# A change to a kernel

A Trainium2 kernel in raw Bass. Each change is traced through the code before it is run; then its result is given, and at the end why.

## The inputs

From the reference program:

~~~python
kernel_name = 'mk_cond_seq_d2_seqx_r8_9f6b7b'
~~~

The reference program's inputs, by name, type and shape:

~~~text
x: float32 [128, 32, 128]
cond_1024: float32 [128, 128]
L0_cond_Wqkv: float32 [128, 384]
L0_cond_bqkv: float32 [384]
L0_cond_Wproj: float32 [128, 128]
L0_cond_bproj: float32 [128]
L0_cond_W1: float32 [128, 512]
L0_cond_b1: float32 [512]
L0_cond_W2: float32 [512, 128]
L0_cond_b2: float32 [128]
L0_cond_Wt: float32 [128, 768]
L0_cond_bt: float32 [768]
L0_cond_g1: float32 [128]
L0_cond_be1: float32 [128]
L0_cond_g2: float32 [128]
L0_cond_be2: float32 [128]
L1_cond_norm1_w: float32 [128]
L1_cond_film1_w: float32 [128, 256]
L1_cond_film1_b: float32 [256]
L1_cond_q_w: float32 [128, 128]
L1_cond_q_b: float32 [128]
L1_cond_k_w: float32 [128, 128]
L1_cond_k_b: float32 [128]
L1_cond_v_w: float32 [128, 128]
L1_cond_v_b: float32 [128]
L1_cond_proj_w: float32 [128, 128]
L1_cond_proj_b: float32 [128]
L1_cond_norm2_w: float32 [128]
L1_cond_film2_w: float32 [128, 256]
L1_cond_film2_b: float32 [256]
L1_cond_mlp_w1: float32 [128, 512]
L1_cond_mlp_b1: float32 [512]
L1_cond_mlp_w2: float32 [512, 128]
L1_cond_mlp_b2: float32 [128]
~~~

## The kernel

This version passes the check below. Parts that the changes do not touch are left out, as marked.

~~~python
from contextlib import ExitStack
import concourse.bass as bass
from concourse import mybir
F32 = mybir.dt.float32
ALU = mybir.AluOpType
ACT = mybir.ActivationFunctionType
AX_X = mybir.AxisListType.X
P = 128
D = 128
NB = 128
L = 32
H, HD = 16, 8
FF = 512
NC = FF // P
TB = P // L
NT = NB * L // P
TG = 4
NG = NT // TG
GB = TG * TB
GN = TG * P
HQ = 4
VW = HD + 1
OW = H * VW
SCALE0 = HD ** -0.5
SCALE1 = D ** -0.5
OFF_BLOCK = -1.0e30
W_NAMES = [("Wt", 6 * D), ("film1", 2 * D), ("film2", 2 * D), ("Wproj", D), ("v1", D), ("proj1", D),
           ("Wqkv", 3 * D), ("W1_0", FF), ("W2_0", FF), ("q1", D), ("k1", D), ("W1_1", FF), ("W2_1", FF)]
W_AT, W_ALL = {}, 0
# ... lines 30 to 32 left out
C_NAMES = [("bt", 6), ("g1", 1), ("be1", 1), ("g2", 1), ("be2", 1), ("bq", 1), ("bk", 1), ("bv", 1), ("b1_0", NC),
           ("n1", 1), ("n2", 1), ("f1b", 2), ("f2b", 2), ("q1b", 1), ("k1b", 1), ("v1b", 1), ("b1_1", NC)]
C_AT, C_ALL = {}, 0
# ... lines 36 to 38 left out
R_NAMES = ["gate0", "gate1", "bproj0", "b2_0", "bproj1", "b2_1"]
def build(nc, x, cond, weights, columns, rows, out):
    with ExitStack() as ctx:
        def sb(name, shape):
            return ctx.enter_context(nc.sbuf_tensor(name, shape, F32))
        def sem(name):
            return ctx.enter_context(nc.semaphore(name))
        gates_d = nc.dram_tensor("gates_scratch", [NB, 2 * D], F32, kind="Internal").ap()
        values_d = nc.dram_tensor("values_scratch", [2, GN, OW], F32, kind="Internal").ap()
        X = sb("X", [P, NT, D])
        gate = sb("gate", [P, NT, 2 * D])
        W = sb("W", [P, W_ALL])
# ... lines 51 to 54 left out
        A, B = sb("A", [D, 4 * NB]), sb("B", [D, 4 * NB])
        t_mul, one_plus = sb("t_mul", [D, NB]), sb("one_plus", [D, 8])
        gate_b = sb("gate_b", [NB, 2 * D])
        vT, wvp, bcol = sb("vT", [D, D]), sb("wvp", [D, D]), sb("bcol", [D, 2, D])
        q_bias, k_bias, r_sums, r_mask = sb("q_bias", [D, 1]), sb("k_bias", [D, HQ]), sb("r_sums", [D, H]), sb("r_mask", [D, HQ])
        ident, mask, minus_half = (
            sb("ident", [P, P]), sb("mask", [P, P]), sb("minus_half", [P, TG]))
        kind = sb("kind", [P, 3, 4 * NG])
        stats, mv = sb("stats", [P, TG, 6]), sb("mv", [P, TG, 2])
        v_sb, mk, rstd, shift = (sb(n, [P, 2, TG]) for n in ("v_sb", "mk", "rstd", "shift"))
# ... lines 65 to 67 left out
        Qs = sb("Qs", [P, 2, GN])
        Vs = sb("Vs", [P, 2, TG * OW])
        Qx = sb("Qx", [P, 2, GB, HQ, L])
        Kx = sb("Kx", [P, 2, HQ, GN])
# ... lines 72 to 74 left out
        Ss, St = sb("Ss", [P, 2, GN]), sb("St", [P, 2, GN])
        PT = sb("PT", [P, TG, GN])
        rden, On, OTs = sb("rden", [P, 2, 2 * H]), sb("On", [P, 2, GN]), sb("OTs", [P, 2, GN])
        xg, yG, gb = sb("xg", [P, 2, GN]), sb("yG", [P, GN]), sb("gb", [P, GN])
        max1, nmax1 = sb("max1", [P, TG]), sb("nmax1", [P, 2, TG])
        den1, rden1 = sb("den1", [P, 2, TG]), sb("rden1", [P, TG])
        gT = Qx[:, :, :, :, :].rearrange("p v (n b) a t -> p v n (b a t)", n=NC)
        bank = [ctx.enter_context(nc.psum_tensor(f"bank{i}", [P, 512], F32)) for i in range(8)]
        hT_ps, y_ps = bank[0], bank[1]
# ... lines 84 to 92 left out
        stats_done, mv_done, v_ready, rstd_ready = sem("stats_done"), sem("mv_done"), sem("v_ready"), sem("rstd_ready")
        pool_chain, dve_chain = sem("pool_chain"), sem("dve_chain")
        xhat_ready, hT_ready, hA_ready, h_ready = (
            sem(n) for n in ("xhat_ready", "hT_ready", "hA_ready", "h_ready"))
        gb_ready, xg_ready, y_ready, y_used, x_updated = (
            sem(n) for n in ("gb_ready", "xg_ready", "y_ready", "y_used", "x_updated"))
# ... lines 99 to 105 left out
            sem(n) for n in ("s_ready", "smax_ready", "st_ready", "pt_ready", "pv_done"))
        s_used = [sem(f"s_used{i}") for i in range(2)]
        rden_ready, o_used, ot_ready, ot_moved = (sem(n) for n in ("rden_ready", "o_used", "ot_ready", "ot_moved"))
        qkv1_ready, qkv1_moved, s1_ready, s1_masked, max1_ready, sm1_ready, p1_ready, p1T_ready, p1T_moved, rden1_ready = (
            sem(n) for n in ("qkv1_ready", "qkv1_moved", "s1_ready", "s1_masked", "max1_ready", "sm1_ready", "p1_ready", "p1T_ready",
                             "p1T_moved", "rden1_ready"))
        u_ready, g_ready = sem("u_ready"), sem("g_ready")
        out_done = sem("out_done")
        def w(name, i=0, n=D):
            at = W_AT[name][0] + i * n
            return W[:, at:at + n]
        def c(name, i=0):
            at = C_AT[name][0] + i
            return col[:, at:at + 1]
        def r(name):
            return row[:, R_NAMES.index(name), :]
        def by_tile(ap):
            return ap.rearrange("p (t d) -> p t d", t=TG)
        def by_seq(ap):
            return ap.rearrange("p (b t) -> p b t", t=L)
        def wait(eng, s, n):
            if not isinstance(n, int) or n > 0:
                eng.wait_ge(s, n)
        def group_steps(eng, step, first=1, turns=3):
            for g in range(first):
                step(g, g % 2)
            with eng.Fori(0, turns) as i:
                step(i * 2 + first, first % 2)
                step(i * 2 + first + 1, (first + 1) % 2)
            for g in range(first + 2 * turns, NG):
                step(g, g % 2)
        def known(g, low, high):
            return not isinstance(g, int) or low <= g < high
        def x_group(gg):
            if isinstance(gg, int):
                g = gg % NG
                return slice(g * TG, (g + 1) * TG)
            return bass.ds(((gg) % NG) * TG, TG)
        def x_tile(gg, t):
            if isinstance(gg, int):
                return slice((gg % NG) * TG + t, (gg % NG) * TG + t + 1)
            return bass.ds((gg % NG) * TG + t, 1)
        def seqs(gg):
            if isinstance(gg, int):
                return slice(gg * GB, (gg + 1) * GB)
            return bass.ds(gg * GB, GB)
        def one(gg):
            return slice(gg, gg + 1) if isinstance(gg, int) else bass.ds(gg, 1)
        block = ctx.enter_context(nc.Block())
        @block.sync
        def _(sp):
# ... lines 157 to 207 left out
            for half in range(2):
                sp.wait_ge(x_updated, 4 * NG + 1 + half)
                tiles = slice(NT - TG + 2 * half, NT - TG + 2 * half + 2)
                sp.dma_start(ov[:, tiles, :], X[:, tiles, :]).then_inc(out_done, 16)
            sp.wait_ge(out_done, 16 * (NG + 1))
        @block.gpsimd
        def _(pool):
            pool.memset(ident[:, :], 0.0)
            pool.memset(minus_half[:, :], -0.5).then_inc(pool_chain, 1)
            pool.wait_ge(pool_chain, 1)
            pool.affine_select(out=ident[:, :], in_=ident[:, :], compare_op=ALU.not_equal, fill=1.0, base=0,
                               pattern=[[-1, P]], channel_multiplier=1).then_inc(consts_ready, 1)
            def power(gg, p):
                pool.wait_ge(v_ready, gg + 1)
                wait(pool, xhat_ready, gg - 1)
                pool.tensor_tensor(rstd[:, p, :], v_sb[:, p, :], minus_half[:, :], ALU.pow).then_inc(pool_chain, 1)
                pool.wait_ge(pool_chain, gg + 2)
                pool.tensor_tensor(shift[:, p, :], mk[:, p, :], rstd[:, p, :], ALU.mult).then_inc(rstd_ready, 1)
            def add_shift(gg, p, phase=0, g=-1):
                pool.wait_ge(hA_ready, gg + 1)
                if phase == 0:
                    wait(pool, qkv_ready, 3 * (g + 1))
                elif phase == 2:
                    pool.wait_ge(qkv1_ready, 3 * (g + 1))
                else:
                    pool.wait_ge(u_ready, NC * ((phase // 2) * NG + g + 1))
                pool.tensor_tensor(by_seq(h[:, p, :]), by_seq(hA[:, p, :]),
                                   B[:, seqs(gg)].unsqueeze(2).broadcast_to([P, GB, L]), ALU.add).then_inc(h_ready, 1)
# ... lines 236 to 241 left out
            def keep(phase, g, p):
                gg = phase * NG + g
                bias = r(["bproj0", "b2_0", "bproj1", "b2_1"][phase]).unsqueeze(1).broadcast_to([P, TG, D])
                wait(pool, x_updated, gg)
                if phase < 2:
                    wait(pool, xg_ready, gg)
                    pool.tensor_tensor(by_tile(gb[:, :]), gate[:, x_group(g), D * phase:D * (phase + 1)], bias,
                                       ALU.mult).then_inc(gb_ready, 1)
                    pool.wait_ge(gb_ready, gg + 1)
                    pool.tensor_tensor(by_tile(xg[:, p, :]), by_tile(gb[:, :]), X[:, x_group(g), :],
                                       ALU.add).then_inc(xg_ready, 1)
                else:
                    pool.tensor_tensor(by_tile(xg[:, p, :]), X[:, x_group(g), :], bias, ALU.add).then_inc(xg_ready, 1)
            def add_gated(phase, g, p):
                gg = phase * NG + g
                pool.wait_ge(y_used, gg + 2)
                at = x_group(g) if isinstance(g, int) else bass.ds((gg + NG) % NG * TG, TG)
                pool.tensor_tensor(X[:, at, :], by_tile(yG[:, :]), by_tile(xg[:, p, :]), ALU.add).then_inc(x_updated, 1)
# ... lines 260 to 270 left out
            def attention0(g, p):
# ... lines 272 to 283 left out
                if first:
# ... lines 285 to 288 left out
                    keep(0, g, p)
            def scale_rows(gg, p):
                pool.wait_ge(rstd_ready, gg + 1)
                if isinstance(gg, int) and gg == 2 * NG + 3:
                    pool.wait_ge(hT_ready, gg)
                else:
                    pool.wait_ge(hT_ready, gg - 1)
                at = x_group(gg % NG) if isinstance(gg, int) else bass.ds(gg % NG * TG, TG)
                pool.tensor_tensor(by_tile(xhat[:, p, :]), X[:, at, :],
                                   rstd[:, p, :].unsqueeze(2).broadcast_to([P, TG, D]), ALU.mult).then_inc(xhat_ready, 1)
            def attention1(g, p):
                power(2 * NG + g + 3, 1 - p)
                scale_rows(2 * NG + g + 3, 1 - p)
                if isinstance(g, int) and g == 0:
                    add_gated(1, 7, 1)
                keep(2, g, p)
                add_shift(2 * NG + g + 2, p, 2, g)
            def mlp(phase):
                def step(g, p):
                    gg = phase * NG + g
                    first = isinstance(g, int) and g == 0
                    if phase == 1 and first:
                        power(gg + 3, 1 - p)
                        pool.wait_ge(gates_in[2], 16 * TB)
                        keep(1, 0, 0)
                        add_gated(0, 7, 1)
                        add_shift(gg + 2, p, phase, g)
                        return
                    if phase == 1 or known(g, 0, 6):
                        add_shift(gg + 2, p, phase, g)
                    if phase == 1 or known(g, 0, 5):
                        power(gg + 3, 1 - p)
                    if phase == 1:
                        add_gated(1, g - 1, 1 - p)
                    keep(phase, g, p)
                return step
# ... lines 325 to 329 left out
        def _(dve):
            links = [0]
            def link(ins):
                links[0] += 1
                ins.then_inc(dve_pre, 1)
                dve.wait_ge(dve_pre, links[0])
# ... lines 336 to 338 left out
            dve.memset(kind[:, 1, 2 * NG:], 0.0)
            dve.memset(kind[:, 2, 0:2 * NG], 1e-5)
            dve.memset(kind[:, 2, 2 * NG:], 1e-6)
            dve.memset(Vs[:, :, :], 1.0)
            link(dve.memset(mask[:, :], OFF_BLOCK))
            for b in range(TB):
                last = dve.memset(mask[L * b:L * (b + 1), L * b:L * (b + 1)], 0.0)
            link(last)
            dve.wait_ge(consts_ready, 1)
            link(dve.tensor_reduce(r_sums[:, :], ident[:, :].rearrange("p (n d) -> p n d", d=HD), AX_X, ALU.add))
            link(dve.tensor_reduce(r_mask[:, :], r_sums[:, :].rearrange("p (a r) -> p r a", a=HQ), AX_X, ALU.add))
            def row_stats(gg, tiles=range(TG)):
                for t in tiles:
                    last = dve.bn_stats(stats[:, t, :], X[:, x_tile(gg, t), :])
                if tiles[-1] == TG - 1:
                    last.then_inc(stats_done, 1)
            def aggregate(gg, p, layer0=False):
                for t in range(TG):
                    last = dve.bn_aggr(mv[:, t, :], stats[:, t, :])
                last.then_inc(mv_done, 1)
                dve.wait_ge(mv_done, gg + 1)
                wait(dve, rstd_ready, gg - 1)
                if layer0:
                    dve.tensor_scalar(mk[:, p, :], mv[:, :, 0], -1.0, None, ALU.mult).then_inc(dve_chain, 1)
                    dve.tensor_scalar(v_sb[:, p, :], mv[:, :, 1], 1e-5, None, ALU.add).then_inc(v_ready, 1)
                    return
                dve.scalar_tensor_tensor(out=sqm[:, :], in0=mv[:, :, 0], scalar=kind[:, 0, one(gg)], in1=mv[:, :, 0],
                                         op0=ALU.mult, op1=ALU.mult).then_inc(dve_chain, 1)
                dve.tensor_scalar(mk[:, p, :], mv[:, :, 0], kind[:, 1, one(gg)], None, ALU.mult)
                dve.wait_ge(dve_chain, gg + 1)
                dve.scalar_tensor_tensor(out=v_sb[:, p, :], in0=sqm[:, :], scalar=kind[:, 2, one(gg)], in1=mv[:, :, 1],
                                         op0=ALU.add, op1=ALU.add).then_inc(v_ready, 1)
            def modulate(gg, p, stats_of=None):
                if stats_of is not None:
                    dve.wait_ge(stats_done, stats_of + 1)
                dve.wait_ge(hT_ready, gg + 1)
                wait(dve, h_ready, gg - 1)
                dve.tensor_tensor(by_seq(hA[:, p, :]), by_seq(hT_ps[:, :]),
                                  A[:, seqs(gg)].unsqueeze(2).broadcast_to([P, GB, L]), ALU.mult).then_inc(hA_ready, 1)
            def update(phase, g, p):
                gg = phase * NG + g
                if phase == 2:
                    dve.wait_ge(p1_ready, g + 1)
                    dve.reciprocal(rden1[:, :], den1[:, p, :]).then_inc(rden1_ready, 1)
                    dve.wait_ge(rden1_ready, g + 1)
                dve.wait_ge(y_ready, gg + 1)
                if phase < 2:
                    dve.wait_ge(x_updated, gg + 1)
                    dve.tensor_tensor(by_tile(yG[:, :]), by_tile(y_ps[:, :]), gate[:, x_group(g), D * phase:D * (phase + 1)],
                                      ALU.mult).then_inc(y_used, 1)
                elif phase == 2:
                    dve.wait_ge(xg_ready, gg + 1)
                    for t in range(TG):
                        last = dve.scalar_tensor_tensor(
                            out=X[:, x_tile(g, t), :], in0=y_ps[:, P * t:P * (t + 1)], scalar=rden1[:, t:t + 1],
                            in1=xg[:, p, P * t:P * (t + 1)], op0=ALU.mult, op1=ALU.add)
                    last.then_inc(x_updated, 1)
                else:
                    dve.wait_ge(xg_ready, gg + 1)
                    dve.tensor_tensor(X[:, x_group(g), :], by_tile(y_ps[:, :]), by_tile(xg[:, p, :]),
                                      ALU.add).then_inc(x_updated, 1)
            def row_max(g, t):
                if t % 2 == 0:
                    dve.wait_ge(s_ready, 4 * g + t + 1)
                    S = bank[4]
                else:
                    dve.wait_ge(s_copied, 2 * g + t // 2 + 1)
                    S = Sc
# ... lines 407 to 416 left out
            def o_bank(half):
                return bank[6 + half][:, 0:2 * OW].rearrange("p (n w) -> p n w", w=VW)
            def invert_sums(g, half):
                dve.wait_ge(pv_done, 4 * g + 2 * half + 2)
                dve.reciprocal(rden[:, half, :].unsqueeze(2), o_bank(half)[:, :, HD:VW]).then_inc(rden_ready, 1)
            def normalise(g, p, half):
                dve.wait_ge(rden_ready, 2 * g + half + 1)
                dve.tensor_tensor(On[:, p, 2 * P * half:2 * P * (half + 1)].rearrange("p (n d) -> p n d", d=HD),
                                  o_bank(half)[:, :, 0:HD], rden[:, half, :].unsqueeze(2).broadcast_to([P, 2 * H, HD]),
                                  ALU.mult).then_inc(o_used, 1)
            def softmax1(g, p, stats_of=None):
                dve.wait_ge(s1_ready, g + 1)
                dve.tensor_tensor(by_tile(Ss[:, p, :]), by_tile(bank[7][:, :]),
                                  mask[:, :].unsqueeze(1).broadcast_to([P, TG, P]), ALU.add).then_inc(s1_masked, 1)
                if stats_of is not None:
                    row_stats(stats_of, (0, 1))
                dve.wait_ge(s1_masked, g + 1)
                dve.tensor_reduce(max1[:, :], by_tile(Ss[:, p, :]), AX_X, ALU.max).then_inc(max1_ready, 1)
                if stats_of is not None:
                    row_stats(stats_of, (2, 3))
                    dve.wait_ge(stats_done, stats_of + 1)
                dve.wait_ge(max1_ready, g + 1)
                dve.tensor_scalar(nmax1[:, p, :], max1[:, :], -SCALE1, None, ALU.mult).then_inc(sm1_ready, 1)
            def first_stats(gg):
                dve.wait_ge(x_in[gg], 16)
                row_stats(gg)
                dve.wait_ge(stats_done, gg + 1)
                aggregate(gg, gg % 2, True)
            dve.wait_ge(condT_ready, 1)
# ... lines 446 to 507 left out
            def attention0(g, p):
# ... lines 509 to 529 left out
                if not first:
                    if p == 0:
                        dve.wait_ge(gates_in[1], 16 * TB)
                    update(0, g - 1, 1 - p)
                if known(g, 0, NG - 1):
                    turn(g + 1, 0)
                    row_max(g + 1, 1)
                if first:
                    dve.wait_ge(gates_in[0], 16 * TB)
            def mlp(phase):
                def step(g, p):
                    gg = phase * NG + g
                    if isinstance(g, int) and g == 0:
                        if phase == 1:
                            invert_sums(7, 1)
                            normalise(7, 1, 1)
                        else:
                            softmax1(7, 1)
                            update(2, 6, 0)
                    first = isinstance(g, int) and g == 0
                    if phase < 3 or known(g, 0, 5):
                        row_stats(gg + 3)
                    if first and phase == 1:
                        dve.wait_ge(stats_done, gg + 4)
                        aggregate(gg + 3, 1)
                        update(0, 7, 1)
                        dve.wait_ge(gates_in[2], 16 * TB)
                        modulate(gg + 2, p)
                    elif phase < 3 or known(g, 0, 5):
                        modulate(gg + 2, p, gg + 3)
                        aggregate(gg + 3, 1 - p)
                    elif g < 6:
                        modulate(gg + 2, p)
                    if first and phase == 3:
                        update(2, 7, 1)
                    elif not first:
                        update(phase, g - 1, 1 - p)
                return step
            def attention1(g, p):
                if known(g, 1, NG):
                    softmax1(g - 1, 1 - p, 2 * NG + g + 3)
                else:
                    row_stats(2 * NG + g + 3)
                    dve.wait_ge(stats_done, 2 * NG + g + 4)
                aggregate(2 * NG + g + 3, 1 - p)
                if isinstance(g, int) and g == 0:
                    update(1, 7, 1)
                if known(g, 2, NG):
                    update(2, g - 2, p)
                modulate(2 * NG + g + 2, p)
            group_steps(dve, attention0)
            group_steps(dve, mlp(1))
            group_steps(dve, attention1, first=2)
            group_steps(dve, mlp(3), turns=2)
            dve.wait_ge(xg_ready, 4 * NG)
            for half in range(2):
                dve.wait_ge(y_ready, 4 * NG + half)
                lo, hi = 2 * half, 2 * half + 2
                dve.tensor_tensor(X[:, NT - TG + lo:NT - TG + hi, :], by_tile(bank[6 + half][:, :])[:, lo:hi, :],
                                  by_tile(xg[:, 1, :])[:, lo:hi, :], ALU.add).then_inc(x_updated, 1)
        @block.scalar
        def _(act):
# ... lines 592 to 635 left out
            def move_o(g, p):
                act.wait_ge(ot_ready, g + 1)
                act.activation(OTs[:, p, :], bank[1][:, :], ACT.Copy).then_inc(ot_moved, 1)
            def gelus(m, p, chunks=range(NC)):
                for n in chunks:
                    act.wait_ge(u_ready, NC * m + n + 1)
                    bias = c("b1_0" if m_layer[0] == 0 else "b1_1", n)
                    act.activation(gT[:, p, n, :], bank[2 + n][:, :], ACT.Gelu, bias=bias).then_inc(g_ready, 1)
# ... lines 644 to 687 left out
            def mlp(phase):
                def step(g, p):
                    m_layer[0] = phase // 2
                    m = (phase // 2) * NG + g
                    first = isinstance(g, int) and g == 0
                    if first and phase == 3:
                        exps1(7, 1)
                        move_p1(7, 1)
                    gelus(m, p, (0, 1))
                    if first and phase == 1:
                        move_o(7, 1)
                    gelus(m, p, (2, 3))
                    if first and phase == 1:
                        apply(NG + 2, 0)
                    if phase < 3 or not isinstance(g, int) or g < 5:
                        apply(phase * NG + g + 3, 1 - p)
                return step
            def exps1(g, p):
                act.wait_ge(sm1_ready, g + 1)
                act.wait_ge(x_updated, 2 * NG + g)
                for t in range(TG):
                    last = act.activation(St[:, p, P * t:P * (t + 1)], Ss[:, p, P * t:P * (t + 1)], ACT.Exp,
                                          scale=SCALE1, bias=nmax1[:, p, t:t + 1], accum_out=den1[:, p, t:t + 1])
                last.then_inc(p1_ready, 1)
            def move_p1(g, p):
                act.wait_ge(p1T_ready, g + 1)
                act.activation(PT[:, p, :], bank[6][:, :], ACT.Copy).then_inc(p1T_moved, 1)
            def move_qkv1(g, p, which):
                if which == 2 and known(g, 2, NG):
                    act.wait_ge(y_ready, 2 * NG + g - 1)
                act.wait_ge(qkv1_ready, 3 * g + which + 1)
                if which == 0:
                    act.activation(Qs[:, p, :], bank[2][:, :], ACT.Identity, bias=c("q1b")).then_inc(qkv1_moved, 1)
                elif which == 1:
                    act.activation(Kx[:, p, 0, :], bank[3][:, :], ACT.Identity, bias=c("k1b")).then_inc(qkv1_moved, 1)
                else:
                    act.activation(Vs[:, p, 0:GN], bank[4][:, :], ACT.Copy).then_inc(qkv1_moved, 1)
            def attention1(g, p):
                first = isinstance(g, int) and g == 0
                move_qkv1(g, p, 0)
                move_qkv1(g, p, 1)
                if not first:
                    exps1(g - 1, 1 - p)
                move_qkv1(g, p, 2)
                if not first:
                    move_p1(g - 1, 1 - p)
            group_steps(act, mlp(1))
            group_steps(act, attention1, first=2)
            group_steps(act, mlp(3), turns=2)
        @block.tensor
        def _(pe):
            pe.wait_ge(consts_ready, 1)
            pe.wait_ge(cond_in, 16)
            pe.transpose(bank[1][:, 0:NB], c_tok[:, :], ident[:, :]).then_inc(condT_ready, 1)
            def rows_T(gg, p):
                pe.wait_ge(xhat_ready, gg + 1)
                wait(pe, hA_ready, gg)
                for t in range(TG):
                    last = pe.transpose(hT_ps[:, P * t:P * (t + 1)], xhat[:, p, P * t:P * (t + 1)], ident[:, :])
                last.then_inc(hT_ready, 1)
# ... lines 748 to 761 left out
            def up(phase, g, p, chunks=range(NC)):
                m = (phase // 2) * NG + g
                pe.wait_ge(h_ready, phase * NG + g + 1)
                for n in chunks:
                    wait(pe, g_ready, NC * (m - 1) + n + 1)
                    last = pe.matmul(bank[2 + n][:, :], w(f"W1_{phase // 2}", n), h[:, p, :], start=True, stop=True)
                    last.then_inc(u_ready, 1)
# ... lines 769 to 772 left out
            def keys0(g, p):
                wait(pe, kx_ready, HQ * g)
                pe.matmul(bank[3][:, :], w("Wqkv", 1), h[:, p, :], start=True, stop=True).then_inc(qkv_ready, 1)
# ... lines 776 to 804 left out
            def output_T(g, p):
                pe.wait_ge(o_used, 2 * g + 2)
                pe.wait_ge(y_used, g + 1)
                for t in range(TG):
                    last = pe.transpose(bank[1][:, P * t:P * (t + 1)], On[:, p, P * t:P * (t + 1)], ident[:, :])
                last.then_inc(ot_ready, 1)
# ... lines 811 to 876 left out
            def down(phase, g, p, y=(y_ps, y_ps)):
                gg, m = phase * NG + g, (phase // 2) * NG + g
                pe.wait_ge(g_ready, NC * (m + 1))
                if phase == 1:
                    pe.wait_ge(y_used, gg + 1)
                elif y[0] is y_ps:
                    pe.wait_ge(x_updated, gg + 1)
                for t in range(TG):
                    if y[0] is not y_ps and t == TG // 2:
                        last.then_inc(y_ready, 1)
                    for n in range(NC):
                        last = pe.matmul(y[t // 2][:, P * t:P * (t + 1)], gT[:, p, n, P * t:P * (t + 1)],
                                         w(f"W2_{phase // 2}", n), start=(n == 0), stop=(n == NC - 1))
                last.then_inc(y_ready, 1)
            def qkv1(g, p):
                pe.wait_ge(h_ready, 2 * NG + g + 1)
                wait(pe, qkv1_moved, 3 * g)
                pe.matmul(bank[2][:, :], w("q1"), h[:, p, :], start=True, stop=True).then_inc(qkv1_ready, 1)
                pe.matmul(bank[3][:, :], w("k1"), h[:, p, :], start=True, stop=True).then_inc(qkv1_ready, 1)
                for t in range(TG):
                    last = pe.matmul(bank[4][:, P * t:P * (t + 1)], h[:, p, P * t:P * (t + 1)], wvp[:, :],
                                     start=True, stop=True)
                last.then_inc(qkv1_ready, 1)
            def scores1(g, p):
                pe.wait_ge(qkv1_moved, 3 * g + 2)
                wait(pe, s1_masked, g)
                for t in range(TG):
                    at = slice(P * t, P * (t + 1))
                    last = pe.matmul(bank[7][:, at], Qs[:, p, at], Kx[:, p, 0, at], start=True, stop=True)
                last.then_inc(s1_ready, 1)
            def probs_T(g, p):
                pe.wait_ge(p1_ready, g + 1)
                for t in range(TG):
                    last = pe.transpose(bank[6][:, P * t:P * (t + 1)], St[:, p, P * t:P * (t + 1)], ident[:, :])
                last.then_inc(p1T_ready, 1)
            def values1(g, p):
                pe.wait_ge(p1T_moved, g + 1)
                pe.wait_ge(x_updated, 2 * NG + g + 1)
                for t in range(TG):
                    at = slice(P * t, P * (t + 1))
                    last = pe.matmul(y_ps[:, at], PT[:, p, at], Vs[:, p, at], start=True, stop=True)
                last.then_inc(y_ready, 1)
            def mlp(phase):
                def step(g, p):
                    gg = phase * NG + g
                    first = isinstance(g, int) and g == 0
                    if first and phase == 1:
                        output_T(7, 1)
                    elif first:
                        up(phase, g, p, (0, 1))
                        values1(6, 0)
                        up(phase, g, p, (2,))
                        probs_T(7, 1)
                        up(phase, g, p, (3,))
                    elif not (phase == 1 and isinstance(g, int) and g == 1):
                        up(phase, g, p)
                    if first and phase == 1:
                        up(1, 1, 1, (0, 1))
                        project0(7, 1)
                        up(1, 1, 1, (2, 3))
                    if phase < 3 or not isinstance(g, int) or g < 6:
                        rows_T(gg + 2, p)
                    if not first:
                        down(phase, g - 1, 1 - p)
                    elif phase == 3:
                        values1(7, 1)
                return step
            def attention1(g, p):
                first = isinstance(g, int) and g == 0
                if first:
                    pe.wait_ge(g_ready, NC * NG)
                qkv1(g, p)
                if known(g, 2, NG):
                    values1(g - 2, p)
                if first:
                    down(1, 7, 1)
                rows_T(2 * NG + g + 2, p)
                scores1(g, p)
                if known(g, 1, NG):
                    probs_T(g - 1, 1 - p)
            group_steps(pe, mlp(1), first=2)
            group_steps(pe, attention1, first=2)
            group_steps(pe, mlp(3), turns=2)
            down(3, 7, 1, (bank[6], bank[7]))
def kernel(x, cond_1024, L0_cond_Wqkv, L0_cond_bqkv, L0_cond_Wproj, L0_cond_bproj, L0_cond_W1, L0_cond_b1,
# ... lines 962 to 968 left out
    def by_a(m):
        return m.reshape(m.shape[:-1] + (HQ, HQ, HD)).swapaxes(-3, -2).reshape(m.shape)
    def chunks(m):
        return m.reshape(-1, P, m.shape[-1]).swapaxes(0, 1).reshape(P, -1)
# ... lines 973 to 993 left out
    aps = [nc.dram_tensor(n, a.shape, mybir.dt.from_np(a.dtype), kind="ExternalInput").ap() for n, a in arrays.items()]
    out = nc.dram_tensor("out", (NB * L, D), F32, kind="ExternalOutput").ap()
# ... lines 996 to 999 left out
~~~

## The check

Each version is built for the chip and then run in the instruction-level simulator with its race detector on. The run must end, and the outputs must be finite and agree with the reference within bounds. A version can fail by a data race, a semaphore race, a deadlock, NaN or inf, wrong values, a read of memory that it has not written, or a refusal by the build. The simulator fills memory that was never written with NaN and refuses most reads of bytes that still belong to an earlier tile. The race detector takes semaphore waits and drains, with what follows from them, as order. Queue order serves between TensorE's matmuls and transposes, except in the row-tile case below; on another engine it does not order a compute instruction's write after an earlier compute instruction's read, whatever the distance. It also counts as data races, when nothing orders them, two engines on one PSUM bank and 32-partition quadrant, reads included; two matmuls from different row tiles of one tiling mode into one bank and quadrant; and two Pool instructions in which different Q7 cores both read or both write the same 16 partitions, the cores being counted from each operand's start partition. A wait on an engine's compute instruction covers its earlier compute instructions. Most reads of SBUF or PSUM bytes last written under another tensor's name are refused, padding included.

## Change 1, to the kernel above

~~~diff
--- before.py
+++ after.py
@@ -23,7 +23,6 @@
 OW = H * VW
 SCALE0 = HD ** -0.5
 SCALE1 = D ** -0.5
-OFF_BLOCK = -1.0e30
 W_NAMES = [("Wt", 6 * D), ("film1", 2 * D), ("film2", 2 * D), ("Wproj", D), ("v1", D), ("proj1", D),
            ("Wqkv", 3 * D), ("W1_0", FF), ("W2_0", FF), ("q1", D), ("k1", D), ("W1_1", FF), ("W2_1", FF)]
 W_AT, W_ALL = {}, 0
@@ -57,8 +56,7 @@
         gate_b = sb("gate_b", [NB, 2 * D])
         vT, wvp, bcol = sb("vT", [D, D]), sb("wvp", [D, D]), sb("bcol", [D, 2, D])
         q_bias, k_bias, r_sums, r_mask = sb("q_bias", [D, 1]), sb("k_bias", [D, HQ]), sb("r_sums", [D, H]), sb("r_mask", [D, HQ])
-        ident, mask, minus_half = (
-            sb("ident", [P, P]), sb("mask", [P, P]), sb("minus_half", [P, TG]))
+        ident, minus_half = sb("ident", [P, P]), sb("minus_half", [P, TG])
         kind = sb("kind", [P, 3, 4 * NG])
         stats, mv = sb("stats", [P, TG, 6]), sb("mv", [P, TG, 2])
         v_sb, mk, rstd, shift = (sb(n, [P, 2, TG]) for n in ("v_sb", "mk", "rstd", "shift"))
@@ -76,8 +74,8 @@
         PT = sb("PT", [P, TG, GN])
         rden, On, OTs = sb("rden", [P, 2, 2 * H]), sb("On", [P, 2, GN]), sb("OTs", [P, 2, GN])
         xg, yG, gb = sb("xg", [P, 2, GN]), sb("yG", [P, GN]), sb("gb", [P, GN])
-        max1, nmax1 = sb("max1", [P, TG]), sb("nmax1", [P, 2, TG])
-        den1, rden1 = sb("den1", [P, 2, TG]), sb("rden1", [P, TG])
+        max1, den1, rden1 = sb("max1", [P, TG]), sb("den1", [P, TG]), sb("rden1", [P, TG])
+        ssq, squares = sb("ssq", [P, 2, TG]), sb("squares", [P, TG, D])
         gT = Qx[:, :, :, :, :].rearrange("p v (n b) a t -> p v n (b a t)", n=NC)
         bank = [ctx.enter_context(nc.psum_tensor(f"bank{i}", [P, 512], F32)) for i in range(8)]
         hT_ps, y_ps = bank[0], bank[1]
@@ -106,9 +104,9 @@
             sem(n) for n in ("s_ready", "smax_ready", "st_ready", "pt_ready", "pv_done"))
         s_used = [sem(f"s_used{i}") for i in range(2)]
         rden_ready, o_used, ot_ready, ot_moved = (sem(n) for n in ("rden_ready", "o_used", "ot_ready", "ot_moved"))
-        qkv1_ready, qkv1_moved, s1_ready, s1_masked, max1_ready, sm1_ready, p1_ready, p1T_ready, p1T_moved, rden1_ready = (
-            sem(n) for n in ("qkv1_ready", "qkv1_moved", "s1_ready", "s1_masked", "max1_ready", "sm1_ready", "p1_ready", "p1T_ready",
-                             "p1T_moved", "rden1_ready"))
+        qkv1_ready, qk1_moved, v1_moved, s1_ready, max1_ready, s1_used, p1_ready, den1_ready, rden1_ready, p1_scaled, pt1_ready, ssq_ready = (
+            sem(n) for n in ("qkv1_ready", "qk1_moved", "v1_moved", "s1_ready", "max1_ready", "s1_used", "p1_ready", "den1_ready",
+                             "rden1_ready", "p1_scaled", "pt1_ready", "ssq_ready"))
         u_ready, g_ready = sem("u_ready"), sem("g_ready")
         out_done = sem("out_done")
         def w(name, i=0, n=D):
@@ -123,6 +121,8 @@
             return ap.rearrange("p (t d) -> p t d", t=TG)
         def by_seq(ap):
             return ap.rearrange("p (b t) -> p b t", t=L)
+        def over_keys(ap):
+            return ap.unsqueeze(2).broadcast_to([P, TG, L])
         def wait(eng, s, n):
             if not isinstance(n, int) or n > 0:
                 eng.wait_ge(s, n)
@@ -217,11 +217,11 @@
             pool.wait_ge(pool_chain, 1)
             pool.affine_select(out=ident[:, :], in_=ident[:, :], compare_op=ALU.not_equal, fill=1.0, base=0,
                                pattern=[[-1, P]], channel_multiplier=1).then_inc(consts_ready, 1)
-            def power(gg, p):
+            def power(gg, p, skipped=0):
                 pool.wait_ge(v_ready, gg + 1)
                 wait(pool, xhat_ready, gg - 1)
                 pool.tensor_tensor(rstd[:, p, :], v_sb[:, p, :], minus_half[:, :], ALU.pow).then_inc(pool_chain, 1)
-                pool.wait_ge(pool_chain, gg + 2)
+                pool.wait_ge(pool_chain, gg + 2 - skipped)
                 pool.tensor_tensor(shift[:, p, :], mk[:, p, :], rstd[:, p, :], ALU.mult).then_inc(rstd_ready, 1)
             def add_shift(gg, p, phase=0, g=-1):
                 pool.wait_ge(hA_ready, gg + 1)
@@ -296,13 +296,17 @@
                 at = x_group(gg % NG) if isinstance(gg, int) else bass.ds(gg % NG * TG, TG)
                 pool.tensor_tensor(by_tile(xhat[:, p, :]), X[:, at, :],
                                    rstd[:, p, :].unsqueeze(2).broadcast_to([P, TG, D]), ALU.mult).then_inc(xhat_ready, 1)
+            def power1(gg, p):
+                pool.wait_ge(v_ready, gg + 1)
+                wait(pool, xhat_ready, gg - 1)
+                pool.tensor_tensor(rstd[:, p, :], v_sb[:, p, :], minus_half[:, :], ALU.pow).then_inc(rstd_ready, 1)
             def attention1(g, p):
-                power(2 * NG + g + 3, 1 - p)
-                scale_rows(2 * NG + g + 3, 1 - p)
                 if isinstance(g, int) and g == 0:
                     add_gated(1, 7, 1)
+                power1(2 * NG + g + 3, 1 - p)
+                scale_rows(2 * NG + g + 3, 1 - p)
+                add_shift(2 * NG + g + 2, p, 2, g)
                 keep(2, g, p)
-                add_shift(2 * NG + g + 2, p, 2, g)
             def mlp(phase):
                 def step(g, p):
                     gg = phase * NG + g
@@ -316,8 +320,10 @@
                         return
                     if phase == 1 or known(g, 0, 6):
                         add_shift(gg + 2, p, phase, g)
-                    if phase == 1 or known(g, 0, 5):
+                    if phase == 1:
                         power(gg + 3, 1 - p)
+                    elif known(g, 0, 5):
+                        power(gg + 3, 1 - p, NG)
                     if phase == 1:
                         add_gated(1, g - 1, 1 - p)
                     keep(phase, g, p)
@@ -339,11 +345,7 @@
             dve.memset(kind[:, 1, 2 * NG:], 0.0)
             dve.memset(kind[:, 2, 0:2 * NG], 1e-5)
             dve.memset(kind[:, 2, 2 * NG:], 1e-6)
-            dve.memset(Vs[:, :, :], 1.0)
-            link(dve.memset(mask[:, :], OFF_BLOCK))
-            for b in range(TB):
-                last = dve.memset(mask[L * b:L * (b + 1), L * b:L * (b + 1)], 0.0)
-            link(last)
+            link(dve.memset(Vs[:, :, :], 1.0))
             dve.wait_ge(consts_ready, 1)
             link(dve.tensor_reduce(r_sums[:, :], ident[:, :].rearrange("p (n d) -> p n d", d=HD), AX_X, ALU.add))
             link(dve.tensor_reduce(r_mask[:, :], r_sums[:, :].rearrange("p (a r) -> p r a", a=HQ), AX_X, ALU.add))
@@ -352,11 +354,11 @@
                     last = dve.bn_stats(stats[:, t, :], X[:, x_tile(gg, t), :])
                 if tiles[-1] == TG - 1:
                     last.then_inc(stats_done, 1)
-            def aggregate(gg, p, layer0=False):
+            def aggregate(gg, p, layer0=False, skipped=0):
                 for t in range(TG):
                     last = dve.bn_aggr(mv[:, t, :], stats[:, t, :])
                 last.then_inc(mv_done, 1)
-                dve.wait_ge(mv_done, gg + 1)
+                dve.wait_ge(mv_done, gg + 1 - skipped)
                 wait(dve, rstd_ready, gg - 1)
                 if layer0:
                     dve.tensor_scalar(mk[:, p, :], mv[:, :, 0], -1.0, None, ALU.mult).then_inc(dve_chain, 1)
@@ -365,7 +367,7 @@
                 dve.scalar_tensor_tensor(out=sqm[:, :], in0=mv[:, :, 0], scalar=kind[:, 0, one(gg)], in1=mv[:, :, 0],
                                          op0=ALU.mult, op1=ALU.mult).then_inc(dve_chain, 1)
                 dve.tensor_scalar(mk[:, p, :], mv[:, :, 0], kind[:, 1, one(gg)], None, ALU.mult)
-                dve.wait_ge(dve_chain, gg + 1)
+                dve.wait_ge(dve_chain, gg + 1 - skipped)
                 dve.scalar_tensor_tensor(out=v_sb[:, p, :], in0=sqm[:, :], scalar=kind[:, 2, one(gg)], in1=mv[:, :, 1],
                                          op0=ALU.add, op1=ALU.add).then_inc(v_ready, 1)
             def modulate(gg, p, stats_of=None):
@@ -377,22 +379,11 @@
                                   A[:, seqs(gg)].unsqueeze(2).broadcast_to([P, GB, L]), ALU.mult).then_inc(hA_ready, 1)
             def update(phase, g, p):
                 gg = phase * NG + g
-                if phase == 2:
-                    dve.wait_ge(p1_ready, g + 1)
-                    dve.reciprocal(rden1[:, :], den1[:, p, :]).then_inc(rden1_ready, 1)
-                    dve.wait_ge(rden1_ready, g + 1)
                 dve.wait_ge(y_ready, gg + 1)
                 if phase < 2:
                     dve.wait_ge(x_updated, gg + 1)
                     dve.tensor_tensor(by_tile(yG[:, :]), by_tile(y_ps[:, :]), gate[:, x_group(g), D * phase:D * (phase + 1)],
                                       ALU.mult).then_inc(y_used, 1)
-                elif phase == 2:
-                    dve.wait_ge(xg_ready, gg + 1)
-                    for t in range(TG):
-                        last = dve.scalar_tensor_tensor(
-                            out=X[:, x_tile(g, t), :], in0=y_ps[:, P * t:P * (t + 1)], scalar=rden1[:, t:t + 1],
-                            in1=xg[:, p, P * t:P * (t + 1)], op0=ALU.mult, op1=ALU.add)
-                    last.then_inc(x_updated, 1)
                 else:
                     dve.wait_ge(xg_ready, gg + 1)
                     dve.tensor_tensor(X[:, x_group(g), :], by_tile(y_ps[:, :]), by_tile(xg[:, p, :]),
@@ -424,19 +415,33 @@
                 dve.tensor_tensor(On[:, p, 2 * P * half:2 * P * (half + 1)].rearrange("p (n d) -> p n d", d=HD),
                                   o_bank(half)[:, :, 0:HD], rden[:, half, :].unsqueeze(2).broadcast_to([P, 2 * H, HD]),
                                   ALU.mult).then_inc(o_used, 1)
-            def softmax1(g, p, stats_of=None):
+            def softmax1(g, p):
                 dve.wait_ge(s1_ready, g + 1)
-                dve.tensor_tensor(by_tile(Ss[:, p, :]), by_tile(bank[7][:, :]),
-                                  mask[:, :].unsqueeze(1).broadcast_to([P, TG, P]), ALU.add).then_inc(s1_masked, 1)
-                if stats_of is not None:
-                    row_stats(stats_of, (0, 1))
-                dve.wait_ge(s1_masked, g + 1)
-                dve.tensor_reduce(max1[:, :], by_tile(Ss[:, p, :]), AX_X, ALU.max).then_inc(max1_ready, 1)
-                if stats_of is not None:
-                    row_stats(stats_of, (2, 3))
-                    dve.wait_ge(stats_done, stats_of + 1)
+                dve.tensor_reduce(max1[:, :], by_seq(bank[7][:, 0:P]), AX_X, ALU.max).then_inc(max1_ready, 1)
                 dve.wait_ge(max1_ready, g + 1)
-                dve.tensor_scalar(nmax1[:, p, :], max1[:, :], -SCALE1, None, ALU.mult).then_inc(sm1_ready, 1)
+                dve.tensor_tensor(by_seq(Ss[:, p, 0:P]), by_seq(bank[7][:, 0:P]), over_keys(max1[:, :]),
+                                  ALU.subtract).then_inc(s1_used, 1)
+            def normalise1(g, p):
+                dve.wait_ge(p1_ready, g + 1)
+                dve.tensor_reduce(den1[:, :], by_seq(St[:, p, 0:P]), AX_X, ALU.add).then_inc(den1_ready, 1)
+                dve.wait_ge(den1_ready, g + 1)
+                dve.reciprocal(rden1[:, :], den1[:, :]).then_inc(rden1_ready, 1)
+                dve.wait_ge(rden1_ready, g + 1)
+                dve.tensor_tensor(by_seq(St[:, p, P:2 * P]), by_seq(St[:, p, 0:P]), over_keys(rden1[:, :]),
+                                  ALU.mult).then_inc(p1_scaled, 1)
+                dve.wait_ge(p1_scaled, g + 1)
+                if known(g, 2, NG):
+                    dve.wait_ge(y_ready, 2 * NG + g - 1)
+                dve.transpose(PT[:, p, 0:P], St[:, p, P:2 * P]).then_inc(pt1_ready, 1)
+            def move_v1(g, p):
+                dve.wait_ge(qkv1_ready, 3 * g + 3)
+                if known(g, 2, NG):
+                    dve.wait_ge(y_ready, 2 * NG + g - 1)
+                dve.tensor_copy(Vs[:, p, 0:GN], bank[4][:, :]).then_inc(v1_moved, 1)
+            def mean_square(gg, p):
+                dve.wait_ge(ssq_ready, gg - 2 * NG - 2)
+                wait(dve, rstd_ready, gg - 1)
+                dve.tensor_scalar(v_sb[:, p, :], ssq[:, p, :], 1.0 / D, 1e-6, ALU.mult, ALU.add).then_inc(v_ready, 1)
             def first_stats(gg):
                 dve.wait_ge(x_in[gg], 16)
                 row_stats(gg)
@@ -539,12 +544,14 @@
             def mlp(phase):
                 def step(g, p):
                     gg = phase * NG + g
+                    skipped = 0 if phase == 1 else NG
                     if isinstance(g, int) and g == 0:
                         if phase == 1:
                             invert_sums(7, 1)
                             normalise(7, 1, 1)
                         else:
                             softmax1(7, 1)
+                            normalise1(7, 1)
                             update(2, 6, 0)
                     first = isinstance(g, int) and g == 0
                     if phase < 3 or known(g, 0, 5):
@@ -556,8 +563,8 @@
                         dve.wait_ge(gates_in[2], 16 * TB)
                         modulate(gg + 2, p)
                     elif phase < 3 or known(g, 0, 5):
-                        modulate(gg + 2, p, gg + 3)
-                        aggregate(gg + 3, 1 - p)
+                        modulate(gg + 2, p, gg + 3 - skipped)
+                        aggregate(gg + 3, 1 - p, False, skipped)
                     elif g < 6:
                         modulate(gg + 2, p)
                     if first and phase == 3:
@@ -566,17 +573,19 @@
                         update(phase, g - 1, 1 - p)
                 return step
             def attention1(g, p):
-                if known(g, 1, NG):
-                    softmax1(g - 1, 1 - p, 2 * NG + g + 3)
-                else:
-                    row_stats(2 * NG + g + 3)
-                    dve.wait_ge(stats_done, 2 * NG + g + 4)
-                aggregate(2 * NG + g + 3, 1 - p)
-                if isinstance(g, int) and g == 0:
+                first = isinstance(g, int) and g == 0
+                if not first:
+                    softmax1(g - 1, 1 - p)
+                    normalise1(g - 1, 1 - p)
+                move_v1(g, p)
+                if first:
+                    mean_square(2 * NG + g + 3, 1 - p)
                     update(1, 7, 1)
+                modulate(2 * NG + g + 2, p)
+                if not first:
+                    mean_square(2 * NG + g + 3, 1 - p)
                 if known(g, 2, NG):
                     update(2, g - 2, p)
-                modulate(2 * NG + g + 2, p)
             group_steps(dve, attention0)
             group_steps(dve, mlp(1))
             group_steps(dve, attention1, first=2)
@@ -692,7 +701,6 @@
                     first = isinstance(g, int) and g == 0
                     if first and phase == 3:
                         exps1(7, 1)
-                        move_p1(7, 1)
                     gelus(m, p, (0, 1))
                     if first and phase == 1:
                         move_o(7, 1)
@@ -703,34 +711,32 @@
                         apply(phase * NG + g + 3, 1 - p)
                 return step
             def exps1(g, p):
-                act.wait_ge(sm1_ready, g + 1)
-                act.wait_ge(x_updated, 2 * NG + g)
-                for t in range(TG):
-                    last = act.activation(St[:, p, P * t:P * (t + 1)], Ss[:, p, P * t:P * (t + 1)], ACT.Exp,
-                                          scale=SCALE1, bias=nmax1[:, p, t:t + 1], accum_out=den1[:, p, t:t + 1])
-                last.then_inc(p1_ready, 1)
-            def move_p1(g, p):
-                act.wait_ge(p1T_ready, g + 1)
-                act.activation(PT[:, p, :], bank[6][:, :], ACT.Copy).then_inc(p1T_moved, 1)
-            def move_qkv1(g, p, which):
-                if which == 2 and known(g, 2, NG):
-                    act.wait_ge(y_ready, 2 * NG + g - 1)
+                act.wait_ge(s1_used, g + 1)
+                if known(g, 2, NG):
+                    act.wait_ge(pt1_ready, g - 1)
+                act.activation(St[:, p, 0:P], Ss[:, p, 0:P], ACT.Exp, scale=SCALE1).then_inc(p1_ready, 1)
+            def sum_squares(gg, p, tiles):
+                if tiles[0] == 0:
+                    act.wait_ge(x_updated, gg - NG + 2)
+                    act.wait_ge(v_ready, gg - 1)
+                for t in tiles:
+                    last = act.activation(squares[:, t, :], X[:, x_tile(gg, t), :], ACT.Square, accum_out=ssq[:, p, t:t + 1])
+                if tiles[-1] == TG - 1:
+                    last.then_inc(ssq_ready, 1)
+            def move_qk1(g, p, which):
                 act.wait_ge(qkv1_ready, 3 * g + which + 1)
                 if which == 0:
-                    act.activation(Qs[:, p, :], bank[2][:, :], ACT.Identity, bias=c("q1b")).then_inc(qkv1_moved, 1)
-                elif which == 1:
-                    act.activation(Kx[:, p, 0, :], bank[3][:, :], ACT.Identity, bias=c("k1b")).then_inc(qkv1_moved, 1)
+                    act.activation(Qs[:, p, :], bank[2][:, :], ACT.Identity, bias=c("q1b")).then_inc(qk1_moved, 1)
                 else:
-                    act.activation(Vs[:, p, 0:GN], bank[4][:, :], ACT.Copy).then_inc(qkv1_moved, 1)
+                    act.activation(Kx[:, p, 0, :], bank[3][:, :], ACT.Identity, bias=c("k1b")).then_inc(qk1_moved, 1)
             def attention1(g, p):
                 first = isinstance(g, int) and g == 0
-                move_qkv1(g, p, 0)
-                move_qkv1(g, p, 1)
                 if not first:
                     exps1(g - 1, 1 - p)
-                move_qkv1(g, p, 2)
-                if not first:
-                    move_p1(g - 1, 1 - p)
+                sum_squares(2 * NG + g + 3, 1 - p, (0, 1))
+                move_qk1(g, p, 0)
+                move_qk1(g, p, 1)
+                sum_squares(2 * NG + g + 3, 1 - p, (2, 3))
             group_steps(act, mlp(1))
             group_steps(act, attention1, first=2)
             group_steps(act, mlp(3), turns=2)
@@ -890,31 +896,33 @@
                 last.then_inc(y_ready, 1)
             def qkv1(g, p):
                 pe.wait_ge(h_ready, 2 * NG + g + 1)
-                wait(pe, qkv1_moved, 3 * g)
+                wait(pe, qk1_moved, 2 * g)
                 pe.matmul(bank[2][:, :], w("q1"), h[:, p, :], start=True, stop=True).then_inc(qkv1_ready, 1)
                 pe.matmul(bank[3][:, :], w("k1"), h[:, p, :], start=True, stop=True).then_inc(qkv1_ready, 1)
+                wait(pe, v1_moved, g)
                 for t in range(TG):
                     last = pe.matmul(bank[4][:, P * t:P * (t + 1)], h[:, p, P * t:P * (t + 1)], wvp[:, :],
                                      start=True, stop=True)
                 last.then_inc(qkv1_ready, 1)
             def scores1(g, p):
-                pe.wait_ge(qkv1_moved, 3 * g + 2)
-                wait(pe, s1_masked, g)
+                pe.wait_ge(qk1_moved, 2 * g + 2)
+                wait(pe, s1_used, g)
                 for t in range(TG):
-                    at = slice(P * t, P * (t + 1))
-                    last = pe.matmul(bank[7][:, at], Qs[:, p, at], Kx[:, p, 0, at], start=True, stop=True)
+                    for b in range(TB):
+                        at = slice(P * t + L * b, P * t + L * (b + 1))
+                        last = pe.matmul(bank[7][L * b:L * (b + 1), L * t:L * (t + 1)], Qs[:, p, at], Kx[:, p, 0, at],
+                                         start=True, stop=True)
                 last.then_inc(s1_ready, 1)
-            def probs_T(g, p):
-                pe.wait_ge(p1_ready, g + 1)
+            def wait_values1(g):
+                pe.wait_ge(pt1_ready, g + 1)
+                pe.wait_ge(v1_moved, g + 1)
+                pe.wait_ge(x_updated, 2 * NG + g + 1)
+            def values1(p):
                 for t in range(TG):
-                    last = pe.transpose(bank[6][:, P * t:P * (t + 1)], St[:, p, P * t:P * (t + 1)], ident[:, :])
-                last.then_inc(p1T_ready, 1)
-            def values1(g, p):
-                pe.wait_ge(p1T_moved, g + 1)
-                pe.wait_ge(x_updated, 2 * NG + g + 1)
-                for t in range(TG):
-                    at = slice(P * t, P * (t + 1))
-                    last = pe.matmul(y_ps[:, at], PT[:, p, at], Vs[:, p, at], start=True, stop=True)
+                    for b in range(TB):
+                        rows_of = slice(L * b, L * (b + 1))
+                        last = pe.matmul(y_ps[rows_of, P * t:P * (t + 1)], PT[rows_of, p, L * t:L * (t + 1)],
+                                         Vs[rows_of, p, P * t:P * (t + 1)], start=True, stop=True)
                 last.then_inc(y_ready, 1)
             def mlp(phase):
                 def step(g, p):
@@ -924,10 +932,9 @@
                         output_T(7, 1)
                     elif first:
                         up(phase, g, p, (0, 1))
-                        values1(6, 0)
-                        up(phase, g, p, (2,))
-                        probs_T(7, 1)
-                        up(phase, g, p, (3,))
+                        wait_values1(6)
+                        values1(0)
+                        up(phase, g, p, (2, 3))
                     elif not (phase == 1 and isinstance(g, int) and g == 1):
                         up(phase, g, p)
                     if first and phase == 1:
@@ -939,21 +946,22 @@
                     if not first:
                         down(phase, g - 1, 1 - p)
                     elif phase == 3:
-                        values1(7, 1)
+                        wait_values1(7)
+                        values1(1)
                 return step
             def attention1(g, p):
                 first = isinstance(g, int) and g == 0
                 if first:
                     pe.wait_ge(g_ready, NC * NG)
                 qkv1(g, p)
-                if known(g, 2, NG):
-                    values1(g - 2, p)
                 if first:
                     down(1, 7, 1)
                 rows_T(2 * NG + g + 2, p)
+                if known(g, 2, NG):
+                    wait_values1(g - 2)
                 scores1(g, p)
-                if known(g, 1, NG):
-                    probs_T(g - 1, 1 - p)
+                if known(g, 2, NG):
+                    values1(p)
             group_steps(pe, mlp(1), first=2)
             group_steps(pe, attention1, first=2)
             group_steps(pe, mlp(3), turns=2)
~~~

### Trace

1. Hunks in order.
   - `OFF_BLOCK`, `mask` and `nmax1` go. `den1` loses its parity. `ssq` and `squares` are added, about 1.5 KiB net per partition.
   - Semaphores: `qkv1_moved` splits into `qk1_moved` and `v1_moved`. New are `s1_used`, `den1_ready`, `p1_scaled`, `pt1_ready`, `ssq_ready`.
   - Pool: `power` takes `skipped`; `power1` writes no shift; `attention1` is reordered.
   - DVE: `aggregate` takes `skipped`. `softmax1`, `normalise1`, `move_v1` (bank 4 to Vs) and `mean_square` are new or rewritten. `update(2)` takes the plain add.
   - ACT: one Exp of 128 columns; `sum_squares`; `move_qk1`.
   - PE: `scores1` writes 32x32 blocks into bank 7; `values1` uses 32-row tiles into bank 1; `probs_T` (bank 6) goes.

2. Offset of `x_updated`. `sum_squares` waits `gg - NG + 2`. For gg=19 that is 13, reading X group 3, which is the 12th update. The store waits `4 * NG + 1 + half` after 31 whole updates and two halves, so the count starts one ahead, and 13 means phase 1 group 3 is done. For gg=26 the wait is 20 = 1+16+3, which is `update(2, 2)`, the writer of group 2. Exact.

3. Skipped counts. Through gg=18 there are 19 increments of `stats_done`, `mv_done` and `dve_chain`; `attention1` adds none. At gg+3=27 the waits are 27+1-8=20 and `modulate` waits 19+1=20: the 20th increment. `pool_chain` has 1 from setup plus 19, and the new `pow` makes 21; the wait is 27+2-8=21. `v_ready` and `rstd_ready` stay continuous because `mean_square` and `power1` increment them. `ssq_ready` at gg=19 is 1. All agree.

4. Values of the norm. `kind[:, 1, 2 * NG:]` is 0 and the eps there is 1e-6, so these groups have no mean subtraction; ssq/128 + 1e-6 fits an RMS norm with no shift. kind's row 0 is left out, but variance plus mean squared is the same quantity if it is 1. `scale_rows` used no shift before either.

5. Layout of attention. `scores1` puts q on partition 32b+q and k on column 32t+k. `by_seq` of 128 columns is [P,4,32], and `over_keys` gives [P,4,32]. The max is subtracted, then Exp with scale SCALE1 is taken: a softmax within a sequence, so no mask is needed. The Trainium skill's VectorE page says a DVE transpose does independent 32x32 blocks, so `PT[32b+k, 32t+q]` is exactly lhsT for `Vs[rows_of]`, whose rows are the keys. Output lands on rows 32b+q. Scaling before the product replaces the rden1 factor.

6. Do the row tiles of `values1` collide? Row tile b writes only `y_ps[L*b:L*(b+1)]`, quadrant b. Different row tiles never share a quadrant of bank 1. The Trainium skill's TensorE page allows starts 0/32/64/96, with row and column tile following the operands, and says matmuls complete in program order, so the last increment stands for all 16. Each product is a single start/stop group, so cleared bits harm nothing.

7. Bank 7: both DVE reads precede `s1_used`, and `scores1(g)` waits `s1_used >= g`. Bank 4: `qkv1(g)` waits `v1_moved >= g`. Does `up(3, 0, 0, (2, 3))` overwrite bank 4 before `move_v1(7)` has read it? `wait_values1(6)` precedes it, and its `v1_moved >= 7` covers only group 6; `pt1_ready >= 7` comes before `move_v1(7)` in DVE order too. But its `x_updated >= 23` = 1+16+6 is `update(2, 5)`, issued in DVE trip 7 after `move_v1(7)`. That wait covers the read. Banks 2 and 3 were freed by `qk1_moved >= 16` in `scores1(7)`.

8. Buffer reuse. Vs and PT at g: the writers wait `y_ready >= 2 * NG + g - 1`, which is `values1(g-2)` done. At loop trip 2, `normalise1(1)` waits 16, already true. Their phase 0 readers are behind `pv_done` and the later phases. St first half: `exps1` waits `pt1_ready >= g - 1`. St second half: `p1_ready` follows that same wait. Ss[p]: DVE had `p1_ready` of g-1. max1: the `p1_ready` wait follows `s1_used`. den1 and rden1: waited within `normalise1`. Qs and Kx: `exps1(g-1)` follows `scores1(g-1)`, later than the reads of g-2.

9. `squares` is rewritten each trip with no direct wait. For tiles 2 and 3, `exps1(g-1)` waits `s1_used >= g`; DVE issued that after `mean_square` of the previous trip, which waited `ssq_ready`. So the writes are ordered. ssq[p]: `v_ready >= gg - 1` is `mean_square(gg-2)`. v_sb: `rstd_ready >= gg - 1`. rstd: `xhat_ready >= gg - 1`.

10. Deadlock, trip 0. PE `qkv1(0)` needs `h_ready` 17 from Pool's phase 1. ACT sums squares and moves Q and K. DVE does `move_v1(0)`, `mean_square(19)`, then `update(1, 7)` once `down(1, 7)` is done. Pool `add_gated(1, 7)` follows, then `power1(19)` and `scale_rows(19)`, whose `hT_ready >= 19` comes from `rows_T(18)`, needing `hA_ready` 18 from phase 1. `modulate(18)`, then `add_shift(18)`. It closes.

11. Middle trip g=4. DVE: `softmax1(3)` uses scores of PE trip 3; `normalise1(3)` uses ACT `exps1(3)` and `y_ready` 18. `move_v1(4)` waits `y_ready` 19, `values1(2)` at the end of PE trip 4. PE gets there through `rows_T(22)` (Pool trip 3), `wait_values1(2)` (`pt1_ready` 3 and `x_updated` 19, both DVE trip 3) and `scores1(4)` (`s1_used` 4, already issued this trip, and `qk1_moved` 10 from ACT, which needs `exps1(3)`, X, `v_ready` 22 (DVE trip 2) and `qkv1(4)`). No cycle. ACT's `x_updated` 17 is `add_gated` and `update` through the end of phase 1. Last: `softmax1(7)` and `normalise1(7)` in mlp(3) precede `update(2, 6)`; ACT does `exps1(7)` first; PE `wait_values1(6)` needs only trip 7 results. `values1(7)` needs `x_updated` 24, `update(2, 6)`. Closed.

12. Pool order: `keep(2, g)` after `add_shift`. xg[p] is freed by `x_updated >= 16+g`, that is `update(2, g-2)`; DVE issues it after `modulate(18+g)`, which does not need this keep. `update(2, g-2)` needs only `keep(2, g-2)`.

13. Legality. `subtract` takes one PSUM and one SBUF input. The transpose is SBUF to SBUF with both dims a multiple of 32. GpSimd touches no PSUM. The Square has a [P,1,D] input against a [P,D] output; the removed `update` mixed such shapes on DVE, while ACT's `apply` is left out, so a small doubt stays. Phase 3's X reads by `row_stats(27)` follow `y_ready` 23, behind `x_updated` 23.

14. No fault is found. The riskiest access is `up`'s write of bank 4 after `move_v1(7)`, closed by `pe.wait_ge(x_updated, 2 * NG + g + 1)` in `wait_values1(6)`. The remaining doubt is the builder's view of the 32-row fp32 matmuls, the DVE transpose and the Square shapes. The forecast is a pass.

Verdict before the run: it passes the check (chance of passing: 86 in 100).

### Result

The version failed with a data race.

~~~text
RaceCondition: Single-core race (core 0)
READ(xg) without proper synchronization with prior op WRITE(xg) which is Pool instruction #131, but this READ is only synchronized with Pool instructions through #130.
Prior Instruction I-585 :  PL TensorTensor wait:S[gb_ready]>=16 out=[dt.float32@xg_set+512:[[1024, 128], [1, 512]]] in=[dt.float32@gb_set:[[512, 128], [1, 512]], dt.float32@X_set+3584:[[4096, 128], [1, 512]]] op=AluOpType.add  update:S[xg_ready]++1
Current Instruction I-587 :  PL TensorTensor wait:S[y_used]>=17 out=[dt.float32@X_set+3584:[[4096, 128], [1, 512]]] in=[dt.float32@yG_set:[[512, 128], [1, 512]], dt.float32@xg_set+512:[[1024, 128], [1, 512]]] op=AluOpType.add  update:S[x_updated]++1
~~~

## Trying a fix

Both instructions are Pool's. I-585, Pool #131, waits `gb_ready` >= 16: it is the second instruction of `keep(1, 7, 1)`, the add, which writes half 1 of xg (offset 512). I-587 waits `y_used` >= 17: it is `add_gated(1, 7, 1)`, which reads that half with order only through #130, given by the gb_ready wait. DVE's `update(1, 7)` raises `y_used` without waiting for `xg_ready`, so it brings no order on #131. Before the change, the `pool_chain` wait in `power(19, 1)` stood between the two and covered the write. The change moves `add_gated(1, 7, 1)` ahead, and `power1` has no such wait. The repair must wait for `keep(1, 7, 1)`: gg is 15, so `xg_ready` >= 16. Placed before the moved call, it keeps the new order. In phase 1's other trips `power` still precedes `add_gated`, and phase 2's `update` waits `xg_ready` itself.

~~~diff
--- before.py
+++ after.py
@@ -303,4 +303,5 @@
             def attention1(g, p):
                 if isinstance(g, int) and g == 0:
+                    pool.wait_ge(xg_ready, 2 * NG)
                     add_gated(1, 7, 1)
                 power1(2 * NG + g + 3, 1 - p)
~~~

The sixteenth `xg_ready` increment belongs to #131, already issued, so the wait orders the read and cannot deadlock. The next increment, `keep(2, 0)`, is issued after it. No count or space changes. Reuse of xg in phase 2 remains behind `x_updated` 16 and 17. The risk is a second fault hidden later in the run: the other `pool_chain` waits that phase 2 lost, the 32-row matmuls, or left-out lines. A recount of these found none. Chance of passing: 85 in 100.

The patched version passed the check.

The run confirms that one wait for the sixteenth `xg_ready` increment removes the race, and that no second fault is hidden under this check; the patched version was not run on a chip. The recount made before the run could not take in the left-out lines; for them only the run speaks. It cures the fault and adds no more order than the read needs. The Pool must finish the write of xg before it starts `add_gated(1, 7, 1)`; the new order of the calls stays. A wait for `gg + 1` inside `add_gated` would be another place.

## Why change 1 failed

The rule comes from the check: a read of what the same Pool queue wrote needs a wait or an explicit drain that covers the write, and queue order does not serve. Before the change the cover was there only in passing: the `pow` of `power(19)` followed `keep` and incremented `pool_chain`, so `pool.wait_ge(pool_chain, gg + 2)` covered everything the Pool had issued before.

For a chip it is unclear: the Trainium skill's GPSIMD page reports stale reads where a different core wrote the partitions, and here both operands start at partition 0, so each core reads its own.

The trace in hindsight. No step tested the moved read against the write just before it. Step 1 noted that Pool's `attention1` is reordered. Step 10 then wrote "Pool `add_gated(1, 7)` follows, then `power1(19)`" but followed it only for deadlock. Step 12, the step on Pool order, took up only `keep(2, g)` after `add_shift`.

The printed code showed the gap. `mlp(1)` ends with `keep(phase, g, p)`, whose last instruction increments `xg_ready`, while `add_gated` contains only `pool.wait_ge(y_used, gg + 2)`.

Step 14's "No fault is found" is therefore false. The recounted semaphore offsets of steps 2, 3 and 7 hold, and the patched version passed with them unchanged.

To carry over. When a change moves an instruction ahead of another on the same queue, list the waits it formerly stood behind. Check that each buffer it reads still has a wait or an explicit drain covering the write, and each buffer it writes one covering the earlier accesses; between TensorE's matmuls and transposes, the row-tile case apart, queue order serves. The lost cover may be a wait on an unrelated semaphore that served only in passing.
